# A change to a kernel

A Trainium2 kernel in raw Bass. Each change is traced through the code before it is run; then its result is given, and at the end why.

## The inputs

From the reference program:

~~~python
kernel_name = 'mk_xattn_ffn_d1_seqx_r4_a95ef8'
~~~

The reference program's inputs, by name, type and shape:

~~~text
x: float32 [8, 256, 512]
ctx_512: float32 [8, 256, 128]
L0_ffn_gate_w: float32 [512, 8]
L0_ffn_w_gate: float32 [8, 512, 352]
L0_ffn_w_up: float32 [8, 512, 352]
L0_ffn_w_down: float32 [8, 352, 512]
L0_ffn_sw_gate: float32 [512, 704]
L0_ffn_sw_up: float32 [512, 704]
L0_ffn_sw_down: float32 [704, 512]
~~~

## The kernel

This version passes the check below. Parts that the changes do not touch are left out, as marked.

~~~python
from contextlib import ExitStack
import concourse.bass as bass
from concourse import mybir
P = 128
F32 = mybir.dt.float32
F32R = mybir.dt.float32r
BF16 = mybir.dt.bfloat16
I32 = mybir.dt.int32
U32 = mybir.dt.uint32
ALU = mybir.AluOpType
ACT = mybir.ActivationFunctionType
AX_X = mybir.AxisListType.X
B, S, E = 8, 256, 512
KV, G, D = 8, 4, 16
H = KV * G
T = B * S
NT = T // P
ST = S // P
EC = E // P
HALF = KV // 2
# ... lines 21 to 24 left out
NE, TOP, HID = 8, 2, 352
SETS = 2
# ... lines 27 to 29 left out
W_COLS = DOWN_AT + HC * E
PIECES = 4
SLOT_TILES = (TOP * T) // P + NE - 1
LOOP_TILES = 4
# ... lines 34 to 40 stand in the diff
Q_RUNS = ((0, 3, 0, 1), (0, 2, 3, 1), (0, 1, 5, 1))
K_RUNS = ((0, 1, 0, 3), (1, 1, 3, 2), (2, 1, 5, 1))
ROWS = TERMS * D
ROWS_MAX = ROWS + 2
def rsqrt_newton(eng, chain, out, variance, v, t):
    chain(eng.tensor_scalar(v, variance, EPS, None, ALU.add))
    chain(eng.tensor_scalar(out.bitcast(I32), v.bitcast(I32), -0.5, RSQRT_SEED, ALU.mult, ALU.add))
    chain(eng.tensor_scalar(v, v, -0.5, None, ALU.mult))
    for _ in range(NEWTON):
        chain(eng.tensor_tensor(t, out, out, ALU.mult))
        chain(eng.tensor_tensor(t, t, v, ALU.mult))
        chain(eng.scalar_tensor_tensor(out=out, in0=t, scalar=1.5, in1=out, op0=ALU.add, op1=ALU.mult))
# ... lines 53 to 74 left out
    for s, job, away in JOBS:
# ... lines 76 to 86 left out
def attention(nc, x_res, ident, ident_bf, ln2, x, ctx512, q_scr, k_scr, xg, sh, sl, shared_src):
    mean2, rstd2 = ln2
    x_dram = x.rearrange("b (t p) e -> b p t e", p=P)
    ctx_dram = ctx512.rearrange("b (t p) e -> b p t e", p=P)
    with ExitStack() as ctx:
        def sb(name, shape, dt=F32):
            return ctx.enter_context(nc.sbuf_tensor(name, shape, dt))
        def psum(name, shape, dt=F32):
            return ctx.enter_context(nc.psum_tensor(name, shape, dt))
        def sem(name):
            return ctx.enter_context(nc.semaphore(name))
        stats = sb("stats", [P, NT, 6])
        mean_var = sb("mean_var", [P, NT, 2])
        rstd = sb("rstd", [P, NT])
        var = sb("var", [P, NT])
        newton = sb("newton", [P, NT])
# ... lines 103 to 134 left out
        ln_step = sem("ln_step")
# ... lines 136 to 162 left out
        block = ctx.enter_context(nc.Block())
# ... lines 164 to 355 left out
        def _(dve):
            done = [0]
            def chain(ins):
                done[0] += 1
                ins.then_inc(ln_step, 1)
                dve.wait_ge(ln_step, done[0])
            def statistics(t0, t1):
# ... lines 363 to 375 stand in the diff
                t = ST * b + st
                nc.vector.tensor_scalar(xn[:, st], x_res[:, bass.ds(t, 1), :].rearrange("p o c -> p (o c)"), mean_var[:, bass.ds(t, 1), 0],
                                        rstd[:, bass.ds(t, 1)], ALU.subtract, ALU.mult).then_inc(xn_ready[st], 1)
            def query_rest(b, n, st):
# ... lines 380 to 382 left out
                nc.vector.tensor_tensor(q_rest[:], job_bank(f"query_{st}", n).rearrange("p (c s) -> p c s", s=P), q_part[:, n % 2, :, 0, st * P:(st + 1) * P],
                                        ALU.subtract).then_inc(job_read[f"query_{st}"], 1)
# ... lines 385 to 437 left out
            for b in range(2):
# ... lines 439 to 444 left out
                for st in range(ST):
# ... lines 446 to 449 left out
                    if b == 0:
# ... lines 451 to 454 left out
                        nc.vector.tensor_tensor(low, q_rest[:], middle, ALU.subtract).then_inc(q_split, 1)
            key_rest(1, 1)
            for k in range(KV):
                for st in range(ST):
                    take_max(0, 0, k, st)
                if k == HALF - 1:
                    split_max(0, 0, 0)
# ... lines 462 to 502 stand in the diff
                if job.startswith("out"):
                    half, st = job_index(job)
# ... lines 505 to 507 left out
            def do_job(name, b, n):
                if not name.startswith(("max", "out")):
                    bank = job_bank(name, n)
                if name.startswith("query"):
                    st = int(name[-1])
                    pe.wait_ge(xn_ready[st], b + 1)
                    for c in range(EC):
                        last = nc.tensor.transpose(bank[:, c * P:(c + 1) * P], xn[:, st, c * P:(c + 1) * P], ident[:])
# ... lines 516 to 608 left out
class Splitter:
    def __init__(self, nc, pool, stage, high_loaded, stage_loaded, split):
        self.nc, self.pool, self.stage = nc, pool, stage
        self.high_loaded, self.stage_loaded, self.split = high_loaded, stage_loaded, split
    @staticmethod
    def part(buffer, piece):
        col, rows, chunks, width, _ = piece
        return buffer[0:rows, col:col + chunks * width].rearrange("p (c j) -> p c j", j=width)
    def staged(self, k, piece):
        _, rows, chunks, width, _ = piece
# ... lines 619 to 623 left out
    def subtract(self, k, piece, high, low):
        self.pool.wait_ge(self.high_loaded[k % PIECES], 16 * (k // PIECES) + 16)
        self.pool.wait_ge(self.stage_loaded[k % 2], 16 * (k // 2) + 16)
# ... lines 627 to 633 stand in the diff
            return ctx.enter_context(nc.sbuf_tensor(name, shape, dt))
        def psum(name, shape, dt=F32):
            return ctx.enter_context(nc.psum_tensor(name, shape, dt))
        def sem(name):
            return ctx.enter_context(nc.semaphore(name))
        GT = 4
        xn = sb("xn2", [P, 2, E])
# ... lines 641 to 689 stand in the diff
                act.wait_ge(turned, t + 1)
                nc.scalar.activation(xt[:, (nt // GT) % 2, :, (nt % GT) * P:(nt % GT + 1) * P], ps_t[:, nt % 2].rearrange("p (c s) -> p c s", s=P),
                                     ACT.Copy).then_inc(copied, 1)
            for t in range(NT):
                copy_tile(t, t)
                if t % GT == GT - 1:
                    g = t // GT
# ... lines 697 to 703 stand in the diff
            def project(g):
                pe.wait_ge(copied, GT * g + GT)
                if g >= 1:
                    pe.wait_ge(lt_ready, g)
                for c in range(EC):
                    last = nc.tensor.matmul(ps_l[:], gw[:, c], xt[:, g % 2, c], start=(c == 0), stop=(c == EC - 1))
                last.then_inc(projected, 1)
            def turn_back(g):
                pe.wait_ge(lt_ready, g + 1)
                for j in range(GT):
                    last = nc.tensor.transpose(ps_r[:, GT * g + j], lt[:, g % 2, j * P:(j + 1) * P], ident[0:NE, 0:NE])
                last.then_inc(back, 1)
            for t in range(NT):
                pe.wait_ge(xn_ready, t + 1)
                if t >= 2:
                    pe.wait_ge(copied, t - 1)
                for c in range(EC):
                    last = nc.tensor.transpose(ps_t[:, t % 2, c * P:(c + 1) * P], xn[:, t % 2, c * P:(c + 1) * P], ident[:])
                last.then_inc(turned, 1)
                if t % GT == 1 and t > GT:
                    turn_back(t // GT - 1)
                if t % GT == 0 and t >= GT:
# ... lines 726 to 735 stand in the diff
            def chain(ins):
                done[0] += 1
                ins.then_inc(step, 1)
                dve.wait_ge(step, done[0])
            for t in range(NT):
                if t >= 2:
                    dve.wait_ge(turned, t - 1)
# ... lines 743 to 805 stand in the diff
    units = SETS * t_n
    r_n = SLOT_TILES if routed else 0
    tag = "a" if routed else "b"
    with ExitStack() as ctx:
        def sb(name, shape, dt=F32):
            return ctx.enter_context(nc.sbuf_tensor(name + tag, shape, dt))
        def psum(name, shape, dt=F32):
            return ctx.enter_context(nc.psum_tensor(name + tag, shape, dt))
        def sem(name):
            return ctx.enter_context(nc.semaphore(name + tag))
        x_in = sb("x_in", [P, 2 if routed else 1, E])
# ... lines 817 to 820 left out
        if routed:
            w_high, w_low = sb("w_high", [P, 2, W_COLS], F32R), sb("w_low", [P, 2, W_COLS], F32R)
            stage = sb("stage", [P, 2, UP_AT])
            to_sort = sb("to_sort", [P, 2, E])
            token = sb("token", [P, 1])
            y_out = to_sort
# ... lines 827 to 832 stand in the diff
        x_turned, x_high_ready, x_split = sem("x_turned"), sem("x_high_ready"), sem("x_split")
        up_done, silu_done, hidden_ready = sem("up_done"), sem("silu_done"), sem("hidden_ready")
        h_turned, h_high_ready, h_split = sem("h_turned"), sem("h_high_ready"), sem("h_split")
# ... lines 836 to 841 stand in the diff
        else:
            y_loaded = [sem(f"y_loaded{i}") for i in range(2)]
            part_ready, result_ready, stored = sem("part_ready"), sem("result_ready"), [sem(f"stored{i}") for i in range(2)]
        block = ctx.enter_context(nc.Block())
        @block.sync
        def _(sp):
            if routed:
                for par in range(2):
                    sp.wait_ge(sorted_[par], 16 * TOP * NT // 2)
# ... lines 851 to 869 left out
            else:
# ... lines 871 to 873 left out
                with sp.Fori(0, t_n) as m:
                    store(2 * m, 0, m)
                    store(2 * m + 1, 1, m + t_first)
                for par in range(2):
                    sp.wait_ge(stored[par], 16 * t_n)
        @block.gpsimd
        def _(pool):
            nc.gpsimd.memset(hidden[:, HID:], 0.0).then_inc(pad_set, 1)
            if routed:
# ... lines 883 to 901 stand in the diff
                        nc.gpsimd.tensor_tensor(token[:], token[:], token[:], ALU.add).then_inc(buffer_free, 1)
                        pool.wait_ge(buffer_free, e - 1)
                    some = range(PIECES * e, PIECES * e + PIECES)
                    for k in some:
                        splitter.load_high(k, pieces[k], w_high[:, e % 2])
                    for k in some:
                        splitter.subtract(k, pieces[k], w_high[:, e % 2], w_low[:, e % 2])
                        if k + 2 < NE * PIECES:
                            splitter.load_stage(k + 2, pieces[k + 2])
            else:
                def gather(k, nk, par, t):
                    if nk >= 2:
                        pool.wait_ge(result_ready, k - 1)
                    for j in range(TOP):
                        pool.indirect_dma_start(out=y_in[:, par, j], out_offset=None, in_=y[:, :],
                                                in_offset=bass.IndirectOffsetOnAxis(ap=slots[:, j, t:t + 1], axis=0)).then_inc(y_loaded[par], 16)
# ... lines 918 to 923 left out
        def _(act):
            def x_part(a):
                act.wait_ge(x_turned, a + 1)
                nc.scalar.activation(x_high[:], ps_x[:], ACT.Copy).then_inc(x_high_ready, 1)
            def silu(q):
                act.wait_ge(up_done, q + 1)
                nc.scalar.activation(gated[:], ps_g[:, 0:HID], ACT.Silu).then_inc(silu_done, 1)
            def h_part(q):
                act.wait_ge(h_turned, q + 1)
                nc.scalar.activation(h_high[:], ps_h[:], ACT.Copy).then_inc(h_high_ready, 1)
            def shared_tile(m, last):
                silu(2 * m)
                h_part(2 * m)
                silu(2 * m + 1)
                if not last:
                    x_part(m + 1)
                h_part(2 * m + 1)
            x_part(0)
            with act.Fori(0, t_n - 1) as m:
                shared_tile(m, False)
            shared_tile(t_n - 1, not routed)
            if routed:
                with act.Fori(0, r_n - 1) as i:
                    silu(units + i)
                    x_part(t_n + i + 1)
                    h_part(units + i)
                silu(units + r_n - 1)
                h_part(units + r_n - 1)
        @block.vector
        def _(dve):
            def normalize(out_ap, t):
# ... lines 955 to 963 stand in the diff
            def hide(q):
                dve.wait_ge(silu_done, q + 1)
                nc.vector.tensor_tensor(hidden[:, 0:HID], ps_u[:, 0:HID], gated[:], ALU.mult).then_inc(hidden_ready, 1)
# ... lines 967 to 977 stand in the diff
                dve.wait_ge(down_done, 2 * m + 2)
                row = x_res[:, bass.ds(m + t_first, 1), :].rearrange("p o c -> p (o c)")
                nc.vector.tensor_tensor(row, row, ps_y[:], ALU.add).then_inc(y_read, 1)
            def combine(k, nk, par, m, t):
                if routed:
                    return
                dve.wait_ge(y_loaded[par], 32 * m + 32)
                if nk >= 2:
                    dve.wait_ge(stored[par], 16 * m)
                row = x_res[:, bass.ds(t, 1), :].rearrange("p o c -> p (o c)")
                nc.vector.scalar_tensor_tensor(out=result[:, par], in0=y_in[:, par, 0], scalar=weights_out[:, bass.ds(t, 1), 0], in1=row,
                                               op0=ALU.mult, op1=ALU.add).then_inc(part_ready, 1)
                dve.wait_ge(part_ready, k + 1)
                nc.vector.scalar_tensor_tensor(out=result[:, par], in0=y_in[:, par, 1], scalar=weights_out[:, bass.ds(t, 1), 1], in1=result[:, par],
                                               op0=ALU.mult, op1=ALU.add).then_inc(result_ready, 1)
# ... lines 993 to 1023 stand in the diff
                    shared_tile(m, 2)
            shared_tile(t_n - 1, t_n - 1)
            if routed:
                def copy_y(i, ni):
                    dve.wait_ge(down_done, units + i + 1)
                    if ni >= 2:
                        dve.wait_ge(y_stored[ni % 2], 8 * (i - ni % 2))
                    else:
                        dve.wait_ge(sorted_[ni], 16 * TOP * NT // 2)
# ... lines 1033 to 1051 left out
            else:
                add_shared(t_n - 1)
                dve.wait_ge(y_read, t_n)
# ... lines 1055 to 1065 stand in the diff
                if nq >= 1:
                    pe.wait_ge(hidden_ready, q)
                for bank, at in ((ps_g, 0), (ps_u, UP_AT)):
                    for c in range(EC):
                        cols = slice(at + c * HID, at + (c + 1) * HID)
                        for k, (x_part, w_part) in enumerate(((x_high, high), (x_high, low), (x_low, high))):
                            last = nc.tensor.matmul(bank[:, 0:HID], x_part[:, c], w_part(P, cols), start=(c == 0 and k == 0),
                                                    stop=(c == EC - 1 and k == 2))
                last.then_inc(up_done, 1)
            def turn_h(q, nq):
# ... lines 1076 to 1078 left out
                for c in range(HC):
                    last = nc.tensor.transpose(ps_h[:, c], hidden[:, c * P:(c + 1) * P], ident[:])
                last.then_inc(h_turned, 1)
            def down(q, high, low, first, final):
                pe.wait_ge(h_split, q + 1)
                for c in range(HC):
                    rows = P if c < HC - 1 else HID_TAIL
                    cols = slice(DOWN_AT + c * E, DOWN_AT + (c + 1) * E)
                    for k, (h_part, w_part) in enumerate(((h_high, high), (h_high, low), (h_low, high))):
                        last = nc.tensor.matmul(ps_y[:], h_part[0:rows, c], w_part(rows, cols), start=(first and c == 0 and k == 0),
                                                stop=(final and c == HC - 1 and k == 2))
                last.then_inc(down_done, 1)
            def shared(s):
# ... lines 1092 to 1107 stand in the diff
                    pe.wait_ge(y_read, m)
                down(2 * m, *shared(0), True, False)
# ... lines 1110 to 1119 stand in the diff
                return
            def planned(i):
                _, (expert, slot) = nc.values_load_multi_w_load_instructions(plan[0:1, bass.ds(i, 1), :].rearrange("p o k -> p (o k)"),
                                                                           engines=[mybir.EngineType.PE], min_val=0, max_val=NE)
# ... lines 1124 to 1136 left out
            def routed_step(i, ni):
                if ni >= 1:
                    last_tile = planned(i - 1)
                turn_routed(i + 1, ni + 1)
                if ni >= 1:
                    routed_down(i - 1, last_tile)
                else:
                    down(units - 1, *shared(1), False, True)
# ... lines 1145 to 1150 stand in the diff
            with pe.Fori(1, 1 + loops, LOOP_TILES) as i:
                for k in range(LOOP_TILES):
# ... lines 1153 to 1159 left out
def build(nc, x, ctx512, gate_w, w_gate, w_up, w_down, sw_gate, sw_up, sw_down, out):
    q_scr = nc.dram_tensor("q_scr", (B, E, TERMS, S), BF16, kind="Internal").ap()
    k_scr = nc.dram_tensor("k_scr", (B, KV * D, TERMS, S), BF16, kind="Internal").ap()
    xg = nc.dram_tensor("x_sorted", (SLOT_ROWS, E), F32, kind="Internal").ap()
    y = nc.dram_tensor("y_sorted", (SLOT_TILES * P, E), F32, kind="Internal").ap()
    with ExitStack() as ctx:
        def sb(name, shape, dt=F32):
            return ctx.enter_context(nc.sbuf_tensor(name, shape, dt))
        x_res = sb("x_res", [P, NT, E])
        ident = sb("ident", [P, P])
        ident_bf = sb("ident_bf", [P, P], BF16)
        mean2, rstd2 = sb("mean2", [P, NT]), sb("rstd2", [P, NT])
        top_w = sb("top_w", [P, NT, TOP])
        slots = sb("slots", [P, TOP, NT], U32)
# ... lines 1174 to 1183 stand in the diff
    import concourse.bacc as _bacc
    from concourse import mybir as _mybir
# ... lines 1186 to 1196 left out
~~~

## The check

Each version is built for the chip and then run in the instruction-level simulator with its race detector on. The run must end, and the outputs must be finite and agree with the reference within bounds. A version can fail by a data race, a semaphore race, a deadlock, NaN or inf, wrong values, a read of memory that it has not written, or a refusal by the build. The simulator fills memory that was never written with NaN and refuses most reads of bytes that still belong to an earlier tile. The race detector takes semaphore waits and drains, with what follows from them, as order. Queue order serves between TensorE's matmuls and transposes, except in the row-tile case below; on another engine it does not order a compute instruction's write after an earlier compute instruction's read, whatever the distance. It also counts as data races, when nothing orders them, two engines on one PSUM bank and 32-partition quadrant, reads included; two matmuls from different row tiles of one tiling mode into one bank and quadrant; and two Pool instructions in which different Q7 cores both read or both write the same 16 partitions, the cores being counted from each operand's start partition. A wait on an engine's compute instruction covers its earlier compute instructions. Most reads of SBUF or PSUM bytes last written under another tensor's name are refused, padding included.

## Change 1, to the kernel above

~~~diff
--- before.py
+++ after.py
@@ -34,7 +34,8 @@
 ZERO_TILES = -(-SLOT_TILES // B)
 SLOT_ROWS = ZERO_TILES * B * P
 NA = NT // 2
-UNITS_A = SETS * NA
+SORT_AT = 3
+SORT_TILES = NT // 4
 Q_PART = (0, 1, 2, 0, 1, 0)
 K_PART = (0, 0, 0, 1, 1, 2)
 TERMS = len(Q_PART)
@@ -363,13 +364,17 @@
                 for t in range(t0, t1):
                     nc.vector.bn_stats(stats[:, t], x_res[:, t]).then_inc(ln_step, 1)
                     done[0] += 1
+                deviations(t0, t1)
+            def deviations(t0, t1, mean_out=None, rstd_out=rstd):
                 dve.wait_ge(ln_step, done[0])
                 for t in range(t0, t1):
                     nc.vector.bn_aggr(mean_var[:, t], stats[:, t]).then_inc(ln_step, 1)
                     done[0] += 1
                 dve.wait_ge(ln_step, done[0])
                 some = slice(t0, t1)
-                rsqrt_newton(nc.vector, chain, rstd[:, some], mean_var[:, some, 1], var[:, some], newton[:, some])
+                if mean_out is not None:
+                    chain(nc.vector.tensor_copy(mean_out[:, some], mean_var[:, some, 0]))
+                rsqrt_newton(nc.vector, chain, rstd_out[:, some], mean_var[:, some, 1], var[:, some], newton[:, some])
             def normalize(b, n, st):
                 if n >= 1:
                     dve.wait_ge(job_done[f"query_{st}"], b)
@@ -462,41 +467,34 @@
                 if k == HALF:
                     max_to_rows(0, 0, 0)
             split_max(0, 0, 1)
-            def statistics_2(t0, t1):
-                for t in range(t0, t1):
-                    nc.vector.bn_aggr(mean_var[:, t], stats[:, t]).then_inc(ln_step, 1)
-                    done[0] += 1
-                dve.wait_ge(ln_step, done[0])
-                some = slice(t0, t1)
-                chain(nc.vector.tensor_copy(mean2[:, some], mean_var[:, some, 0]))
-                rsqrt_newton(nc.vector, chain, rstd2[:, some], mean_var[:, some, 1], var[:, some], newton[:, some])
             def bn_stats_2(t):
                 dve.wait_ge(added, 4 * (t // ST) + 2 + t % ST + 1)
                 nc.vector.bn_stats(stats[:, t], x_res[:, t]).then_inc(ln_step, 1)
                 done[0] += 1
             def turn(b, n):
                 for k in range(KV):
-                    if n == 0 and k == 2:
-                        statistics(4 * ST, NT)
                     if n + 2 < B and k < ST:
                         normalize(b + 2, n + 2, k)
                     for tc in range(ST):
                         if n + 1 < B:
                             take_max(b + 1, n + 1, k, tc)
                         job(2 * k + tc, b, n)
+                        if n == 0 and 4 * ST + 2 * k + tc < NT:
+                            nc.vector.bn_stats(stats[:, 4 * ST + 2 * k + tc], x_res[:, 4 * ST + 2 * k + tc]).then_inc(ln_step, 1)
+                            done[0] += 1
                         if n == B - 1 and 2 * k + tc >= 2:
                             bn_stats_2(2 * k + tc - 2)
                     if n + 1 < B and k % HALF == HALF - 1:
                         split_max(b + 1, n + 1, k // HALF)
+                if n == 0:
+                    deviations(4 * ST, NT)
             each_batch(dve, turn)
-            dve.wait_ge(ln_step, done[0])
-            statistics_2(0, NT - ST)
+            deviations(0, NT - ST, mean2, rstd2)
             for st in range(ST):
                 normalize_out(B - 1, B - 1, f"out_b{st}")
             for st in range(ST):
                 bn_stats_2(NT - ST + st)
-            dve.wait_ge(ln_step, done[0])
-            statistics_2(NT - ST, NT)
+            deviations(NT - ST, NT, mean2, rstd2)
         @block.tensor
         def _(pe):
             def bank_free(job, b):
@@ -627,7 +625,7 @@
         self.nc.gpsimd.tensor_tensor(self.part(low, piece), self.staged(k, piece), self.part(high, piece).bitcast(F32),
                                      ALU.subtract).then_inc(self.split, 1)
         self.pool.wait_ge(self.split, k + 1)
-def gating(nc, x_res, ident, gate_w, ln2, weights_out, slots, plan, ends):
+def router(nc, x_res, ident, gate_w, ln2, exps):
     mean, rstd = ln2
     with ExitStack() as ctx:
         def sb(name, shape, dt=F32):
@@ -641,49 +639,17 @@
         xt = sb("xt2", [P, 2, EC, GT * P])
         gw = sb("gw", [P, EC, NE])
         lt = sb("lt", [NE, 2, GT * P])
-        logits = sb("logits", [P, NT, NE])
-        best = sb("best", [P, NT, NE])
-        index = sb("index", [P, NT, NE], U32)
-        index_f = sb("index_f", [P, TOP, NT])
         row_max = sb("row_max", [P, NT])
-        row_sum = sb("row_sum", [P, NT])
-        expert_no = sb("expert_no", [P, NE])
-        chosen = [sb(f"chosen{k}", [P, NT, NE]) for k in range(TOP)]
-        mask = sb("mask", [P, NT, NE], BF16)
-        before = sb("before", [P, P], BF16)
-        ones = sb("ones", [P, P], BF16)
-        scan = [sb(f"scan{i}", [P, NT, NE]) for i in range(2)]
-        place = sb("place", [P, NT, NE])
-        picked = sb("picked", [P, NT, NE])
-        tiles_i = sb("tiles_i", [P, NE], I32)
-        tiles = sb("tiles", [P, NE])
-        end_sum = [sb(f"end_sum{i}", [P, NE]) for i in range(2)]
-        tile_no = sb("tile_no", [1, SLOT_TILES])
-        passed = sb("passed", [1, SLOT_TILES, NE])
-        expert_of = sb("expert_of", [1, SLOT_TILES])
-        expert_i = sb("expert_i", [1, SLOT_TILES], I32)
         ps_t = psum("ps_t", [P, 2, EC * P])
         ps_l = psum("ps_l", [NE, GT * P])
         ps_r = psum("ps_r", [P, NT, NE])
-        ps_c = psum("ps_c", [P, 2, NT * NE])
-        gw_loaded, const_set = sem("gw_loaded"), sem("const_set")
+        gw_loaded = sem("gw_loaded")
         step, xn_ready, turned, copied = sem("g_step"), sem("g_xn"), sem("g_turned"), sem("g_copied")
-        projected, lt_ready, back, probs_exp, mask_ready, counted = (sem("g_" + s) for s in ("proj", "lt", "back", "exp", "mask", "count"))
-        max_sub = sem("g_maxsub")
+        projected, lt_ready, back, max_sub, exps_ready = (sem("g_" + s) for s in ("projected", "logits_t", "back", "max_sub", "exps"))
         block = ctx.enter_context(nc.Block())
         @block.sync
         def _(sp):
             sp.dma_start(gw[:], gate_w.rearrange("(c p) e -> p c e", p=P)).then_inc(gw_loaded, 16)
-        @block.gpsimd
-        def _(pool):
-            nc.gpsimd.memset(ones[:], 1.0).then_inc(const_set, 1)
-            pool.wait_ge(const_set, 1)
-            nc.gpsimd.affine_select(out=before[:], in_=ones[:], compare_op=ALU.is_gt, fill=0.0, base=0,
-                                    pattern=[[1, P]], channel_multiplier=-1).then_inc(const_set, 1)
-            pool.wait_ge(const_set, 2)
-            nc.gpsimd.iota(expert_no[:], pattern=[[1, NE]], base=0, channel_multiplier=0, allow_small_or_imprecise_dtypes=True).then_inc(const_set, 1)
-            pool.wait_ge(const_set, 3)
-            nc.gpsimd.iota(tile_no[:], pattern=[[1, SLOT_TILES]], base=0, channel_multiplier=0, allow_small_or_imprecise_dtypes=True).then_inc(const_set, 1)
         @block.scalar
         def _(act):
             def copy_tile(t, nt):
@@ -697,7 +663,7 @@
                     act.wait_ge(projected, g + 1)
                     nc.scalar.activation(lt[:, g % 2], ps_l[:], ACT.Copy).then_inc(lt_ready, 1)
             act.wait_ge(max_sub, 1)
-            nc.scalar.activation(logits[:], logits[:], ACT.Exp).then_inc(probs_exp, 1)
+            nc.scalar.activation(exps[:], exps[:], ACT.Exp).then_inc(exps_ready, 1)
         @block.tensor
         def _(pe):
             pe.wait_ge(gw_loaded, 16)
@@ -726,10 +692,6 @@
                     project(t // GT - 1)
             project(NT // GT - 1)
             turn_back(NT // GT - 1)
-            pe.wait_ge(mask_ready, 1)
-            pe.wait_ge(const_set, 2)
-            nc.tensor.matmul(ps_c[:, 0], before[:], mask[:].rearrange("p t e -> p (t e)"), start=True, stop=True)
-            nc.tensor.matmul(ps_c[:, 1], ones[:], mask[:].rearrange("p t e -> p (t e)"), start=True, stop=True).then_inc(counted, 1)
         @block.vector
         def _(dve):
             done = [0]
@@ -743,63 +705,136 @@
                 nc.vector.tensor_scalar(xn[:, t % 2], x_res[:, t], mean[:, t:t + 1], rstd[:, t:t + 1], ALU.subtract, ALU.mult).then_inc(xn_ready, 1)
             dve.wait_ge(back, NT // GT)
             chain(nc.vector.tensor_reduce(row_max[:], ps_r[:], AX_X, ALU.max))
-            nc.vector.tensor_tensor(logits[:], ps_r[:], row_max[:].unsqueeze(2).to_broadcast([P, NT, NE]), ALU.subtract).then_inc(max_sub, 1)
-            dve.wait_ge(probs_exp, 1)
-            chain(nc.vector.tensor_reduce(row_sum[:], logits[:], AX_X, ALU.add))
-            chain(nc.vector.reciprocal(row_sum[:], row_sum[:]))
-            chain(nc.vector.tensor_tensor(logits[:], logits[:], row_sum[:].unsqueeze(2).to_broadcast([P, NT, NE]), ALU.mult))
+            nc.vector.tensor_tensor(exps[:], ps_r[:], row_max[:].unsqueeze(2).to_broadcast([P, NT, NE]), ALU.subtract).then_inc(max_sub, 1)
+class Routing:
+    STEPS = 12
+    def __init__(self, nc, region, exps, weights_out, slots, plan, ends, ps_count, sems):
+        self.nc, self.exps, self.weights_out, self.slots, self.plan, self.ends = nc, exps, weights_out, slots, plan, ends
+        self.step, self.const_set, self.mask_ready, self.counted, self.slots_ready, self.plan_ready = sems
+        self.before_tile, self.of_tile = (ps_count[:, k].rearrange("p (t e) -> p t e", e=NE) for k in range(2))
+        self.ps_count = ps_count
+        self.done = 0
+        at = 0
+        def scratch(shape, dt=F32):
+            nonlocal at
+            n = 1
+            for size in shape:
+                n *= size
+            words = n if dt != BF16 else n // 2
+            view = region[:, at:at + words].bitcast(dt)
+            at += words
+            if len(shape) == 1:
+                return view
+            return view.rearrange("p (a b) -> p a b", b=shape[1])
+        self.row_sum = scratch([NT])
+        self.best = scratch([NT, NE])
+        self.index = scratch([NT, NE], U32)
+        self.index_f = scratch([TOP, NT])
+        self.chosen = [scratch([NT, NE]) for _ in range(TOP)]
+        self.mask = scratch([NT, NE], BF16)
+        self.before = scratch([P], BF16)
+        self.ones = scratch([P], BF16)
+        self.scan = [scratch([NT, NE]) for _ in range(2)]
+        self.place = scratch([NT, NE])
+        self.picked = scratch([NT, NE])
+        self.tiles_i = scratch([NE], I32)
+        self.tiles = scratch([NE])
+        self.end_sum = [scratch([NE]) for _ in range(2)]
+        self.expert_no = scratch([NE])
+        self.tile_no = scratch([SLOT_TILES])
+        self.passed = scratch([SLOT_TILES, NE])
+        self.expert_of = scratch([SLOT_TILES])
+        self.expert_i = scratch([SLOT_TILES], I32)
+        self.kept = [scratch([E]) for _ in range(SORT_AT)]
+    def constants(self, pool):
+        nc, set_ = self.nc, self.const_set
+        nc.gpsimd.memset(self.ones, 1.0).then_inc(set_, 1)
+        pool.wait_ge(set_, 1)
+        nc.gpsimd.affine_select(out=self.before, in_=self.ones, compare_op=ALU.is_gt, fill=0.0, base=0,
+                                pattern=[[1, P]], channel_multiplier=-1).then_inc(set_, 1)
+        pool.wait_ge(set_, 2)
+        nc.gpsimd.iota(self.expert_no, pattern=[[1, NE]], base=0, channel_multiplier=0, allow_small_or_imprecise_dtypes=True).then_inc(set_, 1)
+        pool.wait_ge(set_, 3)
+        nc.gpsimd.iota(self.tile_no[0:1], pattern=[[1, SLOT_TILES]], base=0, channel_multiplier=0, allow_small_or_imprecise_dtypes=True).then_inc(set_, 1)
+        pool.wait_ge(set_, 4)
+    def count(self, pe):
+        pe.wait_ge(self.mask_ready, 1)
+        pe.wait_ge(self.const_set, 2)
+        mask = self.mask.rearrange("p t e -> p (t e)")
+        self.nc.tensor.matmul(self.ps_count[:, 0], self.before, mask, start=True, stop=True)
+        self.nc.tensor.matmul(self.ps_count[:, 1], self.ones, mask, start=True, stop=True).then_inc(self.counted, 1)
+    def running_sum(self, dve, buffers, n, doublings):
+        for d in doublings:
+            away, src, dst = 1 << d, buffers[d % 2], buffers[1 - d % 2]
+            self.note(dve, self.nc.vector.tensor_copy(dst[:, 0:away], src[:, 0:away]))
+            self.chain(dve, self.nc.vector.tensor_tensor(dst[:, away:n], src[:, away:n], src[:, 0:n - away], ALU.add))
+    def note(self, dve, ins):
+        self.done += 1
+        ins.then_inc(self.step, 1)
+    def chain(self, dve, ins):
+        self.note(dve, ins)
+        dve.wait_ge(self.step, self.done)
+    def vector_step(self, dve, k):
+        nc = self.nc
+        exps, best, index, index_f, chosen, scan, place, tiles = (self.exps, self.best, self.index, self.index_f, self.chosen,
+                                                                  self.scan, self.place, self.tiles)
+        total, end = scan[(NT.bit_length() - 1) % 2], self.end_sum[(NE.bit_length() - 1) % 2]
+        if k == 0:
+            self.chain(dve, nc.vector.tensor_reduce(self.row_sum, exps[:], AX_X, ALU.add))
+            self.chain(dve, nc.vector.reciprocal(self.row_sum, self.row_sum))
+            self.chain(dve, nc.vector.tensor_tensor(exps[:], exps[:], self.row_sum.unsqueeze(2).to_broadcast([P, NT, NE]), ALU.mult))
+        elif k == 1:
             for t in range(NT):
-                nc.vector.max(best[:, t], logits[:, t]).then_inc(step, 1)
-            done[0] += NT
-            dve.wait_ge(step, done[0])
+                self.note(dve, nc.vector.max(best[:, t], exps[:, t]))
+            dve.wait_ge(self.step, self.done)
+        elif k == 2:
             for t in range(NT):
-                nc.vector.max_index(index[:, t], best[:, t], logits[:, t]).then_inc(step, 1)
-            done[0] += NT
-            dve.wait_ge(step, done[0])
-            nc.vector.tensor_copy(weights_out[:], best[:, :, 0:TOP])
-            chain(nc.vector.tensor_copy(index_f[:], index[:, :, 0:TOP].rearrange("p t k -> p k t")))
-            dve.wait_ge(const_set, 4)
-            for k in range(TOP):
-                chain(nc.vector.tensor_tensor(chosen[k][:], expert_no[:].unsqueeze(1).to_broadcast([P, NT, NE]),
-                                              index_f[:, k].unsqueeze(2).to_broadcast([P, NT, NE]), ALU.is_equal))
-            nc.vector.tensor_tensor(mask[:], chosen[0][:], chosen[1][:], ALU.add).then_inc(mask_ready, 1)
-            dve.wait_ge(counted, 1)
-            chain(nc.vector.tensor_copy(scan[0][:], ps_c[:, 1].rearrange("p (t e) -> p t e", e=NE)))
-            away, src = 1, 0
-            while away < NT:
-                nc.vector.tensor_copy(scan[1 - src][:, 0:away], scan[src][:, 0:away]).then_inc(step, 1)
-                done[0] += 1
-                chain(nc.vector.tensor_tensor(scan[1 - src][:, away:NT], scan[src][:, away:NT], scan[src][:, 0:NT - away], ALU.add))
-                away, src = 2 * away, 1 - src
-            total = scan[src]
-            chain(nc.vector.tensor_tensor(place[:], total[:], ps_c[:, 1].rearrange("p (t e) -> p t e", e=NE), ALU.subtract))
-            chain(nc.vector.tensor_tensor(place[:], place[:], ps_c[:, 0].rearrange("p (t e) -> p t e", e=NE), ALU.add))
-            chain(nc.vector.tensor_scalar(tiles_i[:], total[:, NT - 1], float(P - 1), None, ALU.add))
-            chain(nc.vector.tensor_scalar(tiles_i[:], tiles_i[:], P.bit_length() - 1, None, ALU.logical_shift_right))
-            chain(nc.vector.tensor_copy(tiles[:], tiles_i[:]))
-            chain(nc.vector.tensor_copy(end_sum[0][:], tiles[:]))
-            away, src = 1, 0
-            while away < NE:
-                nc.vector.tensor_copy(end_sum[1 - src][:, 0:away], end_sum[src][:, 0:away]).then_inc(step, 1)
-                done[0] += 1
-                chain(nc.vector.tensor_tensor(end_sum[1 - src][:, away:NE], end_sum[src][:, away:NE], end_sum[src][:, 0:NE - away], ALU.add))
-                away, src = 2 * away, 1 - src
-            end = end_sum[src]
-            chain(nc.vector.tensor_tensor(tiles[:], end[:], tiles[:], ALU.subtract))
-            chain(nc.vector.tensor_scalar(tiles[:], tiles[:], float(P), None, ALU.mult))
-            chain(nc.vector.tensor_tensor(place[:], place[:], tiles[:].unsqueeze(1).to_broadcast([P, NT, NE]), ALU.add))
-            for k in range(TOP):
-                chain(nc.vector.tensor_tensor(picked[:], place[:], chosen[k][:], ALU.mult))
-                chain(nc.vector.tensor_reduce(index_f[:, k], picked[:], AX_X, ALU.add))
-            chain(nc.vector.tensor_copy(slots[:], index_f[:]))
-            chain(nc.vector.tensor_tensor(passed[:], tile_no[:].unsqueeze(2).to_broadcast([1, SLOT_TILES, NE]),
-                                          end[0:1].unsqueeze(1).to_broadcast([1, SLOT_TILES, NE]), ALU.is_ge))
-            chain(nc.vector.tensor_reduce(expert_of[:], passed[:], AX_X, ALU.add))
-            chain(nc.vector.tensor_scalar(expert_i[:], expert_of[:], float(NE - 1), None, ALU.min))
-            chain(nc.vector.tensor_copy(plan[:, 0:SLOT_TILES, 0], expert_i[:]))
-            chain(nc.vector.tensor_scalar(plan[:, 0:SLOT_TILES, 1], expert_i[:], 1, None, ALU.bitwise_and))
-            chain(nc.vector.tensor_copy(ends[:], end[0:1]))
-def feed_forward(nc, tiles, routed, x_res, ident, ln2, shared_w, slots, plan, ends, xg, y, out, weights_out, expert_w):
+                self.note(dve, nc.vector.max_index(index[:, t], best[:, t], exps[:, t]))
+            dve.wait_ge(self.step, self.done)
+        elif k == 3:
+            self.note(dve, nc.vector.tensor_copy(self.weights_out[:], best[:, :, 0:TOP]))
+            self.chain(dve, nc.vector.tensor_copy(index_f, index[:, :, 0:TOP].rearrange("p t k -> p k t")))
+            dve.wait_ge(self.const_set, 4)
+            for c in range(TOP):
+                self.chain(dve, nc.vector.tensor_tensor(chosen[c], self.expert_no.unsqueeze(1).to_broadcast([P, NT, NE]),
+                                                        index_f[:, c].unsqueeze(2).to_broadcast([P, NT, NE]), ALU.is_equal))
+            nc.vector.tensor_tensor(self.mask, chosen[0], chosen[1], ALU.add).then_inc(self.mask_ready, 1)
+        elif k == 4:
+            dve.wait_ge(self.counted, 1)
+            self.chain(dve, nc.vector.tensor_copy(scan[0], self.of_tile))
+            self.running_sum(dve, scan, NT, (0, 1))
+        elif k == 5:
+            self.running_sum(dve, scan, NT, range(2, NT.bit_length() - 1))
+        elif k == 6:
+            self.chain(dve, nc.vector.tensor_tensor(place, total, self.of_tile, ALU.subtract))
+            self.chain(dve, nc.vector.tensor_tensor(place, place, self.before_tile, ALU.add))
+            self.chain(dve, nc.vector.tensor_scalar(self.tiles_i, total[:, NT - 1], float(P - 1), None, ALU.add))
+            self.chain(dve, nc.vector.tensor_scalar(self.tiles_i, self.tiles_i, P.bit_length() - 1, None, ALU.logical_shift_right))
+            self.chain(dve, nc.vector.tensor_copy(tiles, self.tiles_i))
+        elif k == 7:
+            self.chain(dve, nc.vector.tensor_copy(self.end_sum[0], tiles))
+            self.running_sum(dve, self.end_sum, NE, range(NE.bit_length() - 1))
+        elif k == 8:
+            self.chain(dve, nc.vector.tensor_tensor(tiles, end, tiles, ALU.subtract))
+            self.chain(dve, nc.vector.tensor_scalar(tiles, tiles, float(P), None, ALU.mult))
+            self.chain(dve, nc.vector.tensor_tensor(place, place, tiles.unsqueeze(1).to_broadcast([P, NT, NE]), ALU.add))
+        elif k == 9:
+            for c in range(TOP):
+                self.chain(dve, nc.vector.tensor_tensor(self.picked, place, chosen[c], ALU.mult))
+                self.chain(dve, nc.vector.tensor_reduce(index_f[:, c], self.picked, AX_X, ALU.add))
+            nc.vector.tensor_copy(self.slots[:], index_f).then_inc(self.slots_ready, 1)
+        elif k == 10:
+            passed, expert_of, expert_i = (a[0:1] for a in (self.passed, self.expert_of, self.expert_i))
+            self.chain(dve, nc.vector.tensor_tensor(passed, self.tile_no[0:1].unsqueeze(2).to_broadcast([1, SLOT_TILES, NE]),
+                                                    end[0:1].unsqueeze(1).to_broadcast([1, SLOT_TILES, NE]), ALU.is_ge))
+            self.chain(dve, nc.vector.tensor_reduce(expert_of, passed, AX_X, ALU.add))
+            self.chain(dve, nc.vector.tensor_scalar(expert_i, expert_of, float(NE - 1), None, ALU.min))
+        else:
+            plan, expert_i = self.plan, self.expert_i[0:1]
+            nc.vector.tensor_copy(plan[:, 0:SLOT_TILES, 0], expert_i).then_inc(self.plan_ready, 1)
+            nc.vector.tensor_scalar(plan[:, 0:SLOT_TILES, 1], expert_i, 1, None, ALU.bitwise_and).then_inc(self.plan_ready, 1)
+            nc.vector.tensor_copy(self.ends[:], end[0:1]).then_inc(self.plan_ready, 1)
+def feed_forward(nc, tiles, routed, exps, x_res, ident, ln2, shared_w, slots, plan, ends, xg, y, out, weights_out, expert_w):
     mean, rstd = ln2
     sh, sl = shared_w
     t_first, t_n = tiles
@@ -827,6 +862,8 @@
         else:
             y_in = sb("y_in", [P, 2, TOP, E])
             result = sb("result", [P, 2, E])
+        def tokens(nm):
+            return routing.kept[nm] if routed and nm < SORT_AT else x_in[:, 0]
         ps_x, ps_g, ps_u = psum("ps_x", [P, EC, P]), psum("ps_g", [P, 512]), psum("ps_u", [P, 512])
         ps_h, ps_y = psum("ps_h", [P, HC, P]), psum("ps_y", [P, E])
         x_normed, x_loaded = sem("x_normed"), [sem(f"x_loaded{i}") for i in range(2)]
@@ -836,6 +873,10 @@
         down_done, y_read = sem("down_done"), sem("y_read")
         pad_set = sem("pad_set")
         if routed:
+            ps_count = psum("ps_count", [P, 2, NT * NE])
+            slots_ready, plan_ready = sem("slots_ready"), sem("plan_ready")
+            sems = tuple(sem(name) for name in ("routing_step", "const_set", "mask_ready", "counted")) + (slots_ready, plan_ready)
+            routing = Routing(nc, w_low[:, 1].bitcast(F32), exps, weights_out, slots, plan, ends, ps_count, sems)
             sort_ready, sorted_ = sem("sort_ready"), [sem(f"sorted{i}") for i in range(2)]
             high_loaded, stage_loaded, weights_split = [sem(f"high_loaded{i}") for i in range(PIECES)], [sem(f"stage_loaded{i}") for i in range(2)], sem("weights_split")
             y_stored, buffer_free = [sem(f"y_stored{i}") for i in range(2)], sem("buffer_free")
@@ -883,19 +924,29 @@
                 pool.wait_ge(pad_set, 1)
                 nc.gpsimd.memset(token[:], 0.0).then_inc(pad_set, 1)
                 pool.wait_ge(pad_set, 2)
+                routing.constants(pool)
+                pool.wait_ge(slots_ready, 1)
                 def scatter(t, par):
-                    pool.wait_ge(sort_ready, t + 1)
+                    if t < SORT_AT:
+                        pool.wait_ge(x_normed, t + 1)
+                    else:
+                        pool.wait_ge(sort_ready, t - SORT_AT + 1)
+                    tile = routing.kept[t] if t < SORT_AT else to_sort[:, par]
                     for k in range(TOP):
                         pool.indirect_dma_start(out=xg[:, :], out_offset=bass.IndirectOffsetOnAxis(ap=slots[:, k, t:t + 1], axis=0),
-                                                in_=to_sort[:, par], in_offset=None).then_inc(sorted_[par], 16)
+                                                in_=tile, in_offset=None).then_inc(sorted_[par], 16)
                 for t in range(NT):
                     scatter(t, t % 2)
                 g, u, d = expert_w
+                pool.wait_ge(plan_ready, 3)
                 splitter = Splitter(nc, pool, stage, high_loaded, stage_loaded, weights_split)
                 pieces = [piece for e in range(NE) for piece in weight_pieces(g[e], u[e], d[e])]
                 for k in range(2):
                     splitter.load_stage(k, pieces[k])
                 for e in range(NE):
+                    if e == 1:
+                        for par in range(2):
+                            pool.wait_ge(sorted_[par], 16 * TOP * NT // 2)
                     if e >= 2:
                         end = pool.value_load(ends[0:1, e - 2:e - 1], min_val=0, max_val=SLOT_TILES)
                         pool.wait_ge(down_done, end + units)
@@ -955,9 +1006,9 @@
                 return nc.vector.tensor_scalar(out_ap, x_res[:, bass.ds(t, 1), :].rearrange("p o c -> p (o c)"), mean[:, bass.ds(t, 1)],
                                                rstd[:, bass.ds(t, 1)], ALU.subtract, ALU.mult)
             def x_norm(m, nm):
-                if nm >= 1:
+                if nm > (SORT_AT if routed else 0):
                     dve.wait_ge(x_turned, m)
-                normalize(x_in[:, 0], m + t_first).then_inc(x_normed, 1)
+                normalize(tokens(nm), m + t_first).then_inc(x_normed, 1)
             def x_part(a):
                 dve.wait_ge(x_high_ready, a + 1)
                 nc.vector.tensor_tensor(x_low[:], ps_x[:], x_high[:].bitcast(F32), ALU.subtract).then_inc(x_split, 1)
@@ -967,11 +1018,16 @@
             def h_part(q):
                 dve.wait_ge(h_high_ready, q + 1)
                 nc.vector.tensor_tensor(h_low[:], ps_h[:], h_high[:].bitcast(F32), ALU.subtract).then_inc(h_split, 1)
-            def to_scatter(m, nm, k):
-                if not routed or nm >= NT // 4:
+            def beside(m, nm, k):
+                if not routed or nm >= SORT_AT + SORT_TILES:
                     return
-                t, nt, par = 4 * m + k, 4 * nm + k, k % 2
-                if nt >= 2:
+                if nm < SORT_AT:
+                    routing.vector_step(dve, 4 * nm + k)
+                    return
+                t, nt, par = 4 * (m - SORT_AT) + k, 4 * (nm - SORT_AT) + k, k % 2
+                if nt < SORT_AT:
+                    return
+                if nt >= SORT_AT + 1:
                     dve.wait_ge(sorted_[par], 16 * (t - par))
                 normalize(to_sort[:, par], t).then_inc(sort_ready, 1)
             def add_shared(m):
@@ -993,31 +1049,33 @@
             def shared_tile(m, nm):
                 last = nm == t_n - 1
                 hide(2 * m)
-                to_scatter(m, nm, 0)
+                beside(m, nm, 0)
                 if not last:
-                    x_norm(m + 1, 1)
+                    x_norm(m + 1, nm + 1)
                 if nm >= 1:
                     add_shared(m - 1)
                 h_part(2 * m)
-                to_scatter(m, nm, 1)
+                beside(m, nm, 1)
                 if nm >= 1 and not routed:
                     dve.wait_ge(y_read, m)
                     combine(2 * m - 1, nm, 1, m - 1, m - 1 + t_first)
                 hide(2 * m + 1)
-                to_scatter(m, nm, 2)
+                beside(m, nm, 2)
                 if routed or not last:
                     x_part(m + 1)
                 h_part(2 * m + 1)
-                to_scatter(m, nm, 3)
+                beside(m, nm, 3)
                 combine(2 * m, 2 * nm, 0, m, m)
             x_norm(0, 0)
             x_part(0)
             shared_tile(0, 0)
             if routed:
-                with dve.Fori(1, NT // 4) as m:
-                    shared_tile(m, 1)
-                with dve.Fori(NT // 4, t_n - 1) as m:
-                    shared_tile(m, NT // 4)
+                for m in range(1, SORT_AT + 1):
+                    shared_tile(m, m)
+                with dve.Fori(SORT_AT + 1, SORT_AT + SORT_TILES) as m:
+                    shared_tile(m, SORT_AT + 1)
+                for m in range(SORT_AT + SORT_TILES, t_n - 1):
+                    shared_tile(m, m)
             else:
                 shared_tile(1, 1)
                 with dve.Fori(2, t_n - 1) as m:
@@ -1055,11 +1113,11 @@
                 combine(2 * t_n - 1, 2, 1, t_n - 1, t_n - 1 + t_first)
         @block.tensor
         def _(pe):
-            def turn_x(a, na, buffer=0):
+            def turn_x(a, na, source):
                 if na >= 1:
                     pe.wait_ge(x_split, a)
                 for c in range(EC):
-                    last = nc.tensor.transpose(ps_x[:, c], x_in[:, buffer, c * P:(c + 1) * P], ident[:])
+                    last = nc.tensor.transpose(ps_x[:, c], source[:, c * P:(c + 1) * P], ident[:])
                 last.then_inc(x_turned, 1)
             def up(q, nq, a, high, low):
                 pe.wait_ge(x_split, a + 1)
@@ -1092,16 +1150,18 @@
                 return (lambda rows, cols: sh[0:rows, s, cols]), (lambda rows, cols: sl[0:rows, s, cols])
             def turn_routed(i, ni):
                 pe.wait_ge(x_loaded[ni % 2], 8 * (i - ni % 2) + 16)
-                turn_x(t_n + i, 1, 1 - ni % 2)
+                turn_x(t_n + i, 1, x_in[:, 1 - ni % 2])
             def shared_tile(m, nm, last):
                 up(2 * m, nm, m, *shared(0))
+                if routed and nm == 1:
+                    routing.count(pe)
                 if nm >= 1:
                     down(2 * m - 1, *shared(1), False, True)
                 turn_h(2 * m, nm)
                 up(2 * m + 1, 1, m, *shared(1))
                 if not last:
                     pe.wait_ge(x_normed, m + 2)
-                    turn_x(m + 1, 1)
+                    turn_x(m + 1, 1, tokens(nm + 1))
                 elif routed:
                     turn_routed(0, 0)
                 if nm >= 1:
@@ -1110,10 +1170,11 @@
                 turn_h(2 * m + 1, 1)
             pe.wait_ge(pad_set, 1)
             pe.wait_ge(x_normed, 1)
-            turn_x(0, 0)
+            turn_x(0, 0, tokens(0))
             shared_tile(0, 0, False)
-            with pe.Fori(1, t_n - 1) as m:
-                shared_tile(m, 1, False)
+            shared_tile(1, 1, False)
+            with pe.Fori(2, t_n - 1) as m:
+                shared_tile(m, 2, False)
             shared_tile(t_n - 1, 1, True)
             if not routed:
                 down(units - 1, *shared(1), False, True)
@@ -1145,6 +1206,7 @@
                 next_tile = planned(i + 1)
                 turn_h(units + i, 1)
                 routed_up(i + 1, next_tile)
+            pe.wait_ge(plan_ready, 3)
             routed_up(0, planned(0))
             routed_step(0, 0)
             loops = (r_n - 2) // LOOP_TILES * LOOP_TILES
@@ -1174,10 +1236,11 @@
         plan, ends = sb("plan", [1, SLOT_TILES + LOOP_TILES, 2], I32), sb("ends", [1, NE], I32)
         sh, sl = sb("shared_high", [P, SETS, W_COLS], F32R), sb("shared_low", [P, SETS, W_COLS], F32R)
         attention(nc, x_res, ident, ident_bf, (mean2, rstd2), x, ctx512, q_scr, k_scr, xg, sh, sl, (sw_gate, sw_up, sw_down))
-        gating(nc, x_res, ident, gate_w, (mean2, rstd2), top_w, slots, plan, ends)
-        feed_forward(nc, (0, NA), True, x_res, ident, (mean2, rstd2), (sh, sl), slots, plan, ends, xg, y, None, top_w, (w_gate, w_up, w_down))
-        feed_forward(nc, (NA, NT - NA), False, x_res, ident, (mean2, rstd2), (sh, sl), slots, plan, ends, xg, y,
-                     out.rearrange("b s e -> (b s) e"), top_w, None)
+        exps = sb("exps", [P, NT, NE])
+        router(nc, x_res, ident, gate_w, (mean2, rstd2), exps)
+        common = (x_res, ident, (mean2, rstd2), (sh, sl), slots, plan, ends, xg, y)
+        feed_forward(nc, (0, NA), True, exps, *common, None, top_w, (w_gate, w_up, w_down))
+        feed_forward(nc, (NA, NT - NA), False, None, *common, out.rearrange("b s e -> (b s) e"), top_w, None)
 _INS = ["x", "ctx_512", "L0_ffn_gate_w", "L0_ffn_w_gate", "L0_ffn_w_up", "L0_ffn_w_down", "L0_ffn_sw_gate", "L0_ffn_sw_up", "L0_ffn_sw_down"]
 def kernel(**inputs):
     import numpy as _np
~~~

### Trace

1. The hunks in order.
 - Constants: UNITS_A goes; SORT_AT = 3 and SORT_TILES = NT//4 = 4 come.
 - Attention vector: `statistics` splits into `deviations`; bn_stats for tiles 8..15 spread over turn n == 0; `statistics_2` replaced by `deviations(..., mean2, rstd2)`.
 - `gating` becomes `router`, ending at Exp into `exps`; its Pool block and ps_c go.
 - `Routing`: scratch views inside `w_low[:, 1]`, twelve vector steps, `constants`, `count`.
 - feed_forward: `tokens`, ps_count, new semaphores, the Pool order, `beside`, loops, `turn_x` source, `plan_ready` wait on PE.
 - build: `exps` allocated, `common` tuple.

2. Attention. NT = 16, ST = 2, B = 8. The old call ran at n == 0, k == 2 for tiles 8..15. Now `4 * ST + 2 * k + tc` runs 8..15 over k 0..3, tc 0..1. The k loop ends, then `deviations(8, 16)` waits ln_step for done[0] and writes rstd and mean_var. Does a normalize use tile >= 8 before that? During turn n = 0 it normalizes batch b+2 = 2, tiles 4 and 5. Turn n = 1 takes batch 3. All below 8. Batch 4 comes in turn 2. Chain calls between bn_stats use done[0] consistently, each increment counted. Does x_res hold tiles 8..15 by then? The load wait is in omitted lines; the old code read them at k == 2 of the same turn, and now tile 8 is read at k = 0, tc = 0.

3. Is the load wait an issue? `statistics` in the printed part has only bn_stats, and the wait, if any, sat either outside the helper or in omitted lines 361-362. The diff context begins "for t in range(t0, t1):" at line 363, straight after `def statistics(t0, t1):` at 362 as line 362 itself, so the helper holds no wait. The old `statistics(4 * ST, NT)` call had no wait beside it either. A wait for the load therefore precedes turn 0, or comes within omitted lines such as those of `job`. `normalize(b+2, n+2, k)` for k = 0 precedes. The deciding line is left out; no printed line carries it.

4. Could each_batch make turn run with b in a Fori while n is static? n == 0 is the first, peeled turn, and bn_stats for n == B-1 also peeled. The stats buffer: `bn_stats_2` writes stats[:, t] in the last turn, ordered by chain waits. `deviations(0, NT - ST, mean2, rstd2)` begins with `dve.wait_ge(ln_step, done[0])`, the same as the removed wait. done[0] inside a Fori: middle turns, n >= 1, have no increments unless they are static, as before. mean_out copy precedes the Newton, chained. Closed.

5. Router. `exps` is allocated after attention, before router. Exp reads after `max_sub`. The wait on `exps_ready` is gone from DVE; the block end is a barrier, as it was for weights and slots passed to the next block. ps_r is read in PSUM by DVE only. Closed.

6. Scratch size. w_low has W_COLS columns per set. HID = 352, EC = 4: gate 1408, UP_AT = 1408, DOWN_AT = 2816, HC = 3, so W_COLS = 2816 + 1536 = 4352 words. Sum: row_sum 16; best 128; index 128; index_f 32; chosen 256; mask 64; before 64; ones 64; scan 256; place 128; picked 128; tiles_i 8; tiles 8; end_sum 16; expert_no 8 gives 1304. SLOT_TILES = 4096·... T = 2048, TOP*T/128 = 32, +7 = 39. tile_no 39 → 1343; passed 312 → 1655; expert_of 39 → 1694; expert_i 39 → 1733; kept 3·512 = 1536 → 3269. That fits 4352. 
 The BF16 `before` has n = 128, words 64, bitcast gives 128 elements: right.

7. Shapes of views. `region` is `w_low[:, 1].bitcast(F32)`, [P, 4352]. index_f shape (TOP, NT): index_f[:, c] gives [P, 16], as before. `self.expert_no.unsqueeze(1)` is [P, 1, 8]. `scan` dst[:, 0:away] slices t. For NT, doublings d = 0..3: total = scan[(5-1)%2] = scan[0]; d = 0 src scan[0], dst scan[1]; d = 3 src scan[1], dst scan[0]. NE: 8.bit_length() = 4, end_sum[3%2] = end_sum[1]; d = 0,1,2: dst 1, 0, 1. Matches. running_sum(…, (0,1)) then range(2, 4). Good. `int` reads under the name: all of it is tensor w_low, both sides the same name.

8. Fp32r rule: w_low is F32R, and the split writes the weights that the matmuls read there as F32R; scratch is written as F32 into w_low set 1 before that, and whether the build takes those F32 writes is not settled here. The transposes read `routing.kept` as F32 with ident F32, so plain. Matmul of BF16 mask and before is legal.

9. When is w_low[:, 1] reused? Expert e = 1's `splitter.subtract(..., w_low[:, 1])` runs on Pool after the waits `sorted_[par] >= 16*2*16/2 = 256` and `plan_ready >= 3`. sorted_ total of 256 per parity implies every scatter landed, hence sources kept read and all sort_ready passed. plan_ready 3 covers DVE's last routing step (k == 11) and, as a wait covers earlier instructions, the rest. Did PE finish reading kept? kept[0..2] are transposed by turn_x(0..2). DVE step 11 lies in tile nm = 2, at its end. PE's transpose of kept[2] is turn_x(2), and `x_part(m+1)` in DVE tile 1 waits x_high_ready which follows x_turned, before step 11. Does `sort_ready` also follow? Yes. The mask reads by PE are covered by `counted`, waited in step 4. Closed.

10. Steps against tiles: `beside(m, nm, k)` uses step 4nm + k: 0..3 in tile 0, 4..7 in tile 1, 8..11 in tile 2. Mask is ready at tile 0's end, k = 3. PE count is in shared_tile(1) after `up(2)`. up(2) needs x_split ≥ 2 and hidden_ready ≥ 2. DVE tile 0: hide(1), step 2, x_part(1), h_part(1), step 3. x_part(1) comes before; up(2) passes. DVE tile 1: hide(2) waits silu_done 3, up_done 3, done by up(2). Then step 4 waits counted; PE count follows up(2) directly. No cycle. const_set 4 from Pool comes after pad_set without needing DVE.

11. pad_set: PE waits pad_set ≥ 1; Pool token memset waits. `constants` waits its own semaphore from 1 to 4; PE waits const_set ≥ 2 while Pool may go to 4; a single incrementer. Fine. PE reads ones too, written at 1; fine. `before` written at increment 2, waited. Partition range of iota tile_no [0:1]: fine. Pool tensors with different cores: each is waited.

12. PSUM: ps_x 1 bank, ps_g 1, ps_u 1, ps_h 3·128·4 = 1536 bytes, ps_y 1, five so far; ps_count 2·128·4 = 1024 bytes. Is ps_count in a bank shared with ps_h? If nc.psum_tensor packs by bytes, ps_h occupies 1536 of bank 3, then ps_y 2048 bytes would straddle; the passing code works, so the allocator pads, or ps_y follows aligned. With packing, ps_y at 7680 would cross banks and matmul would break; the matmul passes, so banks are separate. ps_count is then bank 5. DVE step 4 reads ps_count while PE writes others. Both matmul outputs are in one bank: start=True on the second clears bits of the first but not data, and nothing accumulates. Previously ps_c was the same.

13. DVE x_norm in tile nm writes tokens(nm+1). tokens(0), (1), (2) = kept; tokens(3..7) = x_in[:, 0]. Guard `nm > 3` where nm passed is nm+1: x_norm(3) writes x_in first time, no wait; x_norm(4) waits x_turned ≥ m where m is the parameter... called x_norm(m + 1, nm + 1), with inner `dve.wait_ge(x_turned, m)` = 4 for tile 4: tile 3 turned. Right. Loops: static m 1..3, Fori(4, 7) m = 4..6 with nm 4, static range(7, t_n - 1 = 7) empty, then shared_tile(7, 7). In the Fori nm = 4, `last` = (4 == 7) false. x_norm(5) waits x_turned 5. Good.

14. PE: shared_tile(0,0) turns tokens(1) = kept[1]; shared_tile(1,1) turns tokens(2) = kept[2]; Fori m = 2..6 with nm = 2 turns tokens(3) = x_in: tiles 3..7. Matches. But the final shared_tile(7, 1, True) has nm == 1 and `if routed and nm == 1: routing.count(pe)`.

15. So count(pe) runs a second time, at m = 7, on PE. Waits mask_ready ≥ 1 and const_set ≥ 2 pass at once, and it reads `before`, `ones`, `mask` in w_low[:, 1], writes ps_count, increments counted to 2. Who else touches w_low[:, 1]? Pool's expert 1 splits, gated by sorted_ ≥ 256 on both parities and plan_ready, and by splitting expert 0 first.

16. Is Pool ordered against that second read? Sorting: the last to_sort tile is t = 15, from DVE beside(m = 6, k = 3), as t = 4·(m-3)+k. After this sort_ready, the scatter completes, then Pool splits expert 1 with piece offsets col 0 upwards, covering columns 0..1303, where mask (560..623), before and ones live. PE's count at m = 7 follows up(14), which waits hidden_ready ≥ 14 and x_split ≥ 8. DVE emits normalize(15) after h_part(13); nothing makes Pool wait for PE's tile 7: for e = 1 `down_done` is not waited (e >= 2 only). Nor does PE wait on Pool. Hence write by Pool and read by PE on the same bytes are unordered. plan_ready is met earlier. DVE reading of ps_count is finished by step 6, so the wrong counts harm nothing; values stay intact.

17. Does any path order them? PE count(2) → Pool's write would need Pool to wait on something PE does after tile 7's count; load_high for e = 1 may be gated by nothing. The other direction needs PE's count to wait for a weights_split, whose first wait is in routed_up, later. So neither. The detector works from order, not timing, so it reports whichever comes first.

18. Anything earlier? beside at nm = 3: t = 0..3, nt < 3 returns for 0..2; k = 3 gives t = 3, nt = 3, waits only if nt >= 4: to_sort[:, 1] first use. Scatter(3) waits sort_ready ≥ 1. At nm = 4: t = 4, par 0, waits sorted_[0] ≥ 16·4 = 64: tiles 0, 2 each give 32, so 64. Good. t = 5, par 1: 16·4 = 64: tiles 1, 3. Good. `sorted_` increments of several DMAs are awaited only at full totals. Slots are read after slots_ready. Plan is written before PE's planned(0). No hang or refusal appears.

19. Forecast: the fault met first is the second `routing.count(pe)` from `shared_tile(t_n - 1, 1, True)`, whose reads of mask, before and ones have no order with Pool's expert-1 writes into w_low[:, 1]. It depends on no timing, since no wait links the two. Were timing to interleave, the extra counts would not reach an output. The unseen load wait of step 3 is a lesser doubt. A data race is the expected result.

Verdict before the run: it fails with a data race (chance of passing: 12 in 100).

### Result

The version failed with a data race.

~~~text
RaceCondition: Single-core race (core 0)
WRITE(w_lowa) without proper synchronization with prior op READ(w_lowa) which is PE instruction #2171, but this WRITE is only synchronized with PE instructions through #2145.
Prior Instruction I-5870 :  PE Matmult out=[dt.float32@ps_counta_set+128:[[256, 128], [1, 128]]] in=[dt.bfloat16@w_lowa_set+9824:[[17408, 128], [1, 128]], dt.bfloat16@w_lowa_set+10080:[[17408, 128], [1, 128]]] start_tensor_calc=True stop_tensor_calc=True tile_size=(128, 128) tile_position=(0, 0)  update:S[counteda]++1
Current Instruction I-4867 :  PL TensorTensor wait:S[stage_loaded0a]>=48 out=[dt.float32r@w_lowa_set+4352:[[8704, 128], [1, 1408]]] in=[dt.float32@stagea_set:[[2816, 128], [1, 1408]], dt.float32@w_higha_set+4352:[[8704, 128], [1, 1408]]] op=AluOpType.subtract  update:S[weights_splita]++1
~~~

## Trying a fix

Steps 14 to 17 found this. READ, PE #2171, is the count's second matmul (`mask`, `ones`, output `ps_counta_set+128`), reissued by `shared_tile(t_n - 1, 1, True)`; WRITE I-4867 is expert 1's first `subtract`. From #2145, `up(14)`'s 24 matmuls and two counts reach #2171.

~~~diff
--- before.py
+++ after.py
@@ -1176,5 +1176,5 @@
             with pe.Fori(2, t_n - 1) as m:
                 shared_tile(m, 2, False)
-            shared_tile(t_n - 1, 1, True)
+            shared_tile(t_n - 1, 2, True)
             if not routed:
                 down(units - 1, *shared(1), False, True)
~~~

With 2 the last tile skips `routing.count(pe)` and keeps every `nm >= 1` branch; the Fori tiles pass the same value, and `tokens(nm + 1)` is not reached when `last` holds. The one remaining count raises `counted` to 1, which the vector engine awaits before `slots_ready`, so Pool's write follows it. No space or semaphore total grows. The risk is a second fault in the later routed tiles, whose lines are partly left out. Chance of passing: 90 in 100.

The patched version passed the check.

The pass confirms that the last tile's count was the fault and that the first count and the scratch reuse hold under the check; the patched version was not run on a chip. The patch cures the fault: the repeat is gone, no wait is added, and nothing of the change is given up. The forecast's "keeps every `nm >= 1` branch" rests partly on left-out lines, among them the start of `turn_h`. No other printed call passes 1 as `nm` to PE's `shared_tile` by mistake.

## Why change 1 failed

The rule that decides is the check's: a write on another engine needs order after the earlier read, from a wait or a drain or what follows from them, and a wait that covers one issue of a matmul says nothing of a later issue. Before the change the count stood once, outside any tile helper, and its operands were tensors of their own that no weight split wrote.

By the code, a chip's outputs would not suffer: the repeat only fills `ps_count`, last read in routing step 6, and Pool's write does not depend on it.

The trace in hindsight. Steps 14 to 17 decided it, and they hold.

Step 9 is false in its reason: "The mask reads by PE are covered by `counted`". Only the first pair is; the second pair raises `counted` to 2, which no printed line awaits. Steps 14 to 17 correct it.

Step 17 rests partly on left-out lines, `load_high` among them; the message settles that they do not give the order. Step 3 is false in calling lines 361-362 omitted: they are printed, as the end of `chain` and `def statistics(t0, t1):`. Step 5 misnames the wait that went: it was on `probs_exp`, and `exps_ready` is new in this change. Neither slip bears on the fault. Step 3's load wait is also unseen; the patched version passed with the attention lines untouched, so under the check the loads are ordered before the reads. Step 12's bank placement is an inference from the passing code.

To carry over. When a helper call is guarded by a peeling index such as `nm == 1`, list every call site that passes that value. When its operands move into reused scratch, check that the reusing engine's write is ordered after the last such call, not just the first.
